# A change to a kernel

A Trainium2 kernel in Tile. Each change is traced through the code before it is run; then its result is given, and at the end why.

## The inputs

From the reference program:

~~~python
kernel_name = 'mk_prb_d1_jaxref_r4_f2f730'
~~~

The reference program's inputs, by name, type and shape:

~~~text
L0_attn_x: float32 [16, 512, 256]
L0_attn_Wq: float32 [256, 256]
L0_attn_Wk: float32 [256, 256]
L0_attn_Wv: float32 [256, 256]
L0_attn_Wo: float32 [256, 256]
L0_ffn_router_w: float32 [32, 256]
L0_ffn_router_bias: float32 [32]
L0_ffn_gate_w: float32 [32, 128, 256]
L0_ffn_up_w: float32 [32, 128, 256]
L0_ffn_down_w: float32 [32, 256, 128]
L0_ffn_sgate_w: float32 [512, 256]
L0_ffn_sup_w: float32 [512, 256]
L0_ffn_sdown_w: float32 [256, 512]
~~~

## The kernel

This version passes the check below. Parts that the changes do not touch are left out, as marked.

~~~python
from contextlib import ExitStack
import numpy as np
import concourse.bass as bass
import concourse.tile as tile
from concourse import mybir
from concourse._compat import with_exitstack
from concourse.ap import dram_disjoint_views
# ... lines 8 to 13 stand in the diff
ALU = mybir.AluOpType
AX = mybir.AxisListType
PSUM = bass.MemoryType.PSUM
DRAM = bass.MemoryType.DRAM
P = 128
B, S, D = 16, 512, 256
NT = S // P
T = B * NT
NH, DH, HP = 16, 16, 32
# ... lines 23 to 32 stand in the diff
LOWEST = -3e38
ROPE_BASE = 10000.0
LAG = 10
ROUNDS = B * 2 * 10
# ... lines 37 to 65 stand in the diff
    causal = const.tile([P, S], BF16, tag="causal", name="causal")
    nc.gpsimd.memset(causal, 0.0)
    nc.gpsimd.affine_select(
        out=causal[:, S - P :], in_=causal[:, S - P :], compare_op=ALU.is_ge, fill=MASKED, base=0,
        pattern=[[-1, P]], channel_multiplier=1,
    )
    junk = const.tile([P, S], BF16, tag="junk", name="junk")
    tri = const.tile([P, P], BF16, tag="tri", name="tri")
    ones = const.tile([P, P], BF16, tag="ones", name="ones")
    nc.gpsimd.memset(ones, 1.0)
    nc.gpsimd.affine_select(
        out=tri, in_=ones, compare_op=ALU.is_gt, fill=0.0, base=0,
        pattern=[[1, P]], channel_multiplier=-1,
# ... lines 79 to 85 left out
    sd_sb = const.tile([P, HS // P, D], F32, tag="sd", name="sd_sb")
    nc.scalar.dma_start(sg_sb, sg.rearrange("(c p) h -> p c h", p=P))
    nc.scalar.dma_start(su_sb, su.rearrange("(c p) h -> p c h", p=P))
    nc.scalar.dma_start(sd_sb, sd.rearrange("(c p) d -> p c d", p=P))
    wqkv_sb = const.tile([P, 2, 3 * D], F32, tag="wqkv", name="wqkv_sb")
    wo_sb = const.tile([P, 2, D], F32, tag="wo", name="wo_sb")
    rope_sb = const.tile([P, NT, 2, DH // 2], F32, tag="rope", name="rope_sb")
    nc.scalar.dma_start(wqkv_sb, wqkv.rearrange("(c p) e -> p c e", p=P))
# ... lines 94 to 130 stand in the diff
            for u, w in ((0, sg_sb), (1, su_sb)):
                for c in range(2):
                    nc.tensor.matmul(
                        ps[:, u, :], lhsT=w[:, c, m * P : (m + 1) * P], rhs=hold["xt"][:, c, :],
                        start=(c == 0), stop=(c == 1),
                    )
            glu(pool, hold["h"][:, m, :], ps, f"s{name}_{m}")
        def down():
            hold["py"] = bank([P, 2, D], f"psd_{name}")
            down_half(0)
        def down_half(il):
            for m in range(HS // P):
                nc.tensor.matmul(
# ... lines 144 to 174 stand in the diff
            if dn:
                out.append((1.7, dn[0]))
            if gu:
                out.append((1.7, gu[2]))
            if dn:
# ... lines 180 to 186 stand in the diff
    qk = [fixed.tile([P, 2 * NH, HP], F32, tag=f"qk{i}", name=f"qk{i}") for i in range(2)]
    va = [
        [fixed.tile([P, NH, HP], F32, tag=f"va{s}{i}", name=f"va{s}{i}") for i in range(NT)]
        for s in range(2)
    ]
    top = [
# ... lines 193 to 198 stand in the diff
            nc.gpsimd.memset(qk[i][:, NH:, DH : DH + 1], -1.0)
        for s in range(2):
            for i in range(NT):
                nc.gpsimd.memset(va[s][i], 0.0)
                nc.gpsimd.memset(va[s][i][:, :, DH : DH + 1], 1.0)
# ... lines 204 to 209 stand in the diff
        hot = big.tile([P, T, TOPK, E], BF16, tag="hot", name="hot")
        posr = big.tile([P, T, TOPK], F32, tag="posr", name="posr")
        cum = [big.tile([P, E], BF16, tag=f"cum{k}", name=f"cum{k}") for k in range(2)]
        nc.gpsimd.memset(cum[0], 0.0)
        power = big.tile([P, NT], F32, tag="power", name="power")
        nc.gpsimd.memset(power, -0.5)
        iota_e = big.tile([P, E], F32, tag="iota_e", name="iota_e")
        nc.gpsimd.iota(
# ... lines 218 to 243 stand in the diff
            for i in range(NT):
                nc.vector.bn_stats(bn[:, i, :], xin[b][:, i, :])
                nc.vector.bn_aggr(mv[:, i, :], bn[:, i, :])
            rs = work.tile([P, NT], F32, tag="rs", name=f"rs_{b}")
            nc.gpsimd.tensor_scalar_add(rs, mv[:, :, 1], EPS)
            nc.gpsimd.tensor_tensor(rs, rs, power, ALU.pow)
            xn = work.tile([P, NT, ROW], F32, tag="xn", name=f"xn_{b}", bufs=4)
            for i in range(NT):
                nc.gpsimd.tensor_scalar(
# ... lines 253 to 259 stand in the diff
            return xn
        def turn(b, xn):
            pool, tag = ((ps_q, "q"), (ps_k, "k"))[b % 2]
            pt = pool.tile([P, 2, S], F32, tag=tag, name=f"ptx_{b}")
            for c in range(2):
                for i in range(NT):
                    nc.tensor.transpose(
                        pt[:, c, i * P : (i + 1) * P], xn[:, i, c * P : (c + 1) * P], ident
                    )
            xts[b] = work.tile([P, 2, S], F32, tag="xt", name=f"xt_{b}")
# ... lines 270 to 276 stand in the diff
                    nc.tensor.matmul(
                        pl[i * E : (i + 1) * E, :], lhsT=rw_sb[:, c, :],
                        rhs=xts[b][:, c, i * P : (i + 1) * P],
                        start=(c == 0), stop=(c == 1), skip_group_check=True,
                    )
            lt = work.tile([P, P], F32, tag="lt", name=f"lt_{b}", bufs=2)
            nc.scalar.copy(lt, pl)
            logits[b] = lt
        def choose(b):
            ts = slice(b * NT, (b + 1) * NT)
# ... lines 287 to 305 left out
            wt = wts[b] = work.tile([P, NT, TOPK], F32, tag="wt", name=f"wt_{b}")
# ... lines 307 to 314 left out
            bf = before[b] = work.tile([P, NT, E], BF16, tag="before", name=f"before_{b}")
# ... lines 316 to 321 left out
        def rank(b):
            ts = slice(b * NT, (b + 1) * NT)
# ... lines 324 to 326 left out
            picked = work.tile([P, NT, TOPK, E], F32, tag="picked", name=f"picked_{b}", bufs=2)
            nc.vector.tensor_tensor(
                picked, hot[:, ts, :, :], pr.unsqueeze(2).to_broadcast([P, NT, TOPK, E]), ALU.mult
            )
            nc.vector.tensor_reduce(posr[:, ts, :], picked, AX.X, ALU.add)
            wt = wts.pop(b)
            ssum = work.tile([P, NT], F32, tag="ssum", name=f"ssum_{b}")
# ... lines 334 to 346 stand in the diff
            issue_stores()
            if it + 2 < B:
# ... lines 349 to 357 stand in the diff
                steps[b] = shared_steps(epool, b, 0, xts[b][:, :, : 2 * P], xin[b][:, 0:2, :])
                gu = steps[b][1]
            if it >= 3:
                dn = steps.pop(it - 3)[2]
            if gu:
                gu[0]()
            if 1 <= it < B + 1:
                turn(it - 1, xns[it - 1])
# ... lines 366 to 371 left out
            if 1 <= it < B + 1:
                route(it - 1)
            if gu:
                gu[2]()
            if 1 <= it < B + 1:
                choose(it - 1)
            if 2 <= it < B + 2:
                rank(it - 2)
# ... lines 380 to 402 stand in the diff
            iota_k.unsqueeze(1).to_broadcast([P, E, KMAX]),
            ALU.is_gt,
        )
        nblk = big.tile([P, E], F32, tag="nblk", name="nblk")
        nc.vector.tensor_reduce(nblk, over, AX.X, ALU.add)
        ends = [const.tile([P, E], F32, tag=f"ends{k}", name=f"ends{k}") for k in range(2)]
        nc.vector.tensor_copy(ends[0], nblk)
        end, nxt = ends
        step = 1
        while step < E:
            nc.vector.tensor_copy(nxt[:, :step], end[:, :step])
# ... lines 414 to 426 stand in the diff
            )
# ... lines 428 to 488 stand in the diff
            for c in range(BC):
                for dc in range(2):
                    nc.tensor.transpose(
                        pt[:, dc, c * P : (c + 1) * P], rows[:, c, dc * P : (dc + 1) * P], ident
                    )
            xt[n] = pool.tile([P, 2, BLK], F32, tag="xbt", name=f"xbt_{n}", bufs=3)
            nc.scalar.copy(xt[n], pt)
        def gate_up(n):
# ... lines 497 to 515 stand in the diff
            py = bank([P, BC, D], f"py_{n}")
# ... lines 517 to 523 stand in the diff
            yb = pool.tile([P, BC, D], F32, tag="yb", name=f"yb_{n}", bufs=3)
            weight = wrow.pop(n)
            for c in range(BC):
                nc.scalar.mul(yb[:, c, :], py[:, c, :], weight[:, c : c + 1])
            ybs[n] = yb
        def add_up(n):
            yb, rows = ybs.pop(n), xb.pop(n)
            for c in range(BC):
                nc.gpsimd.indirect_dma_start(
                    out=moe[c],
                    out_offset=bass.IndirectOffsetOnAxis(
                        ap=rows[:, c, ID_AT : ID_AT + 1].bitcast(I32), axis=0
                    ),
                    in_=yb[:, c, :], in_offset=None, compute_op=ALU.add,
                )
        def first(n):
            if n == -2:
                for k in range(3):
# ... lines 542 to 584 stand in the diff
                qts[b] = work.tile([P, NC, S], F32, tag="qt", name=f"qt_{b}")
            tok = slice(i * P, (i + 1) * P)
# ... lines 587 to 593 stand in the diff
            pq3 = pqk.rearrange("p (a e) -> p a e", e=half)
            tcos = work.tile([P, 4 * NH, half], F32, tag="tcos", name=f"tcos_{b}_{i}", bufs=1)
            tsin = work.tile([P, 4 * NH, half], F32, tag="tsin", name=f"tsin_{b}_{i}", bufs=1)
            for dst, s in ((tcos, 0), (tsin, 1)):
                nc.vector.tensor_tensor(
                    dst, pq3,
                    rope_sb[:, i, s, :].unsqueeze(1).to_broadcast([P, 4 * NH, half]),
                    ALU.mult,
# ... lines 602 to 604 left out
            nc.vector.tensor_tensor(
                qk[i % 2][:, :, :half], c4[:, :, 0, :], s4[:, :, 1, :], ALU.subtract
            )
            nc.vector.tensor_tensor(
                qk[i % 2][:, :, half:DH], c4[:, :, 1, :], s4[:, :, 0, :], ALU.add
            )
        def project_v(b, i):
            tok = slice(i * P, (i + 1) * P)
# ... lines 613 to 619 stand in the diff
        def turn(b, i, dst, h0):
            tok = slice(i * P, (i + 1) * P)
            pt = bank([P, NC, P], f"pt_{b}_{i}_{h0}")
            for c in range(NC):
# ... lines 624 to 629 left out
        def scores(r):
# ... lines 631 to 653 left out
            for n in range(max(len(job) for job in jobs)):
                for job in jobs:
                    if n < len(job):
                        dst, lhsT, rhs = job[n]
                        nc.tensor.matmul(dst, lhsT=lhsT, rhs=rhs, start=True, stop=True)
            if r < ROUNDS:
                for c, i, col in BLOCKS_Q[s // 2]:
                    n = (i + 1) * P
                    for h in range(2):
                        at = (g0 + h) * HP + DH
# ... lines 664 to 675 left out
        def cut():
            for pe, j in uncut:
                for _, _, col in BLOCKS_K[j]:
                    diag = pe[:, :, col : col + P]
                    nc.gpsimd.affine_select(
                        out=diag, in_=diag, compare_op=ALU.is_ge, fill=0.0, base=0,
                        pattern=[[0, 2], [1, P]], channel_multiplier=-1,
                    )
            uncut.clear()
        def maxima(b, p, c):
# ... lines 686 to 688 left out
            dst = qts[b][:, 2 * p + c, :]
            nc.vector.tensor_tensor(dst, dst, pt, ALU.add)
        pos_o = {}
        def values(b, p, c):
# ... lines 693 to 705 left out
        def normalized(b, p, c):
            oc = pos_o.pop((b, p, c))
            if c == 0:
                ots[b, p] = work.tile([P, NT, P], F32, tag="ot", name=f"ot_{b}_{p}")
# ... lines 710 to 715 left out
            nc.vector.tensor_tensor(
# ... lines 717 to 720 left out
                rs.unsqueeze(3).to_broadcast([P, NT, 4, DH]),
                ALU.mult,
            )
        def turned(b, p):
            ot = ots.pop((b, p))
            pt = bank([P, S], f"pto_{b}_{p}")
            for i in range(NT):
# ... lines 728 to 738 stand in the diff
                for c in range(2):
                    nc.tensor.matmul(
# ... lines 741 to 748 stand in the diff
        for b in range(B):
            for p in range(2):
# ... lines 751 to 763 stand in the diff
                    r = 20 * b + LAG + 1 + 2 * i
                    at(r, 1.75, lambda b=b, i=i: project(b + 1, i))
# ... lines 766 to 795 stand in the diff
            for cost, step in fill[:2]:
                step()
            del fill[:2]
# ... lines 799 to 836 stand in the diff
        bounds = {0: 0, R_MOE: 1, R_LAST: 2}
        ends = {0: R_MOE, 1: R_LAST, 2: ROUNDS + 6}
        for r in range(last):
            if r in bounds:
# ... lines 841 to 843 left out
                level = (sum(c for c, _ in state["fill"]) + sum(busy[r:until])) / (until - r)
# ... lines 845 to 849 left out
            owed = owed + level - busy[r] if r < ROUNDS + 6 else 1e9
            todo = list(events.get(r, []))
            while state["fill"] and owed > state["fill"][0][0] / 2:
                cost, step = state["fill"].pop(0)
                step()
                owed -= cost
                if todo:
# ... lines 857 to 866 stand in the diff
    import concourse.bacc as bacc
    from concourse.bass_utils import run_bass_kernel_spmd
    given = {k: np.asarray(v) for k, v in inputs.items()}
    def heads_first(name):
        return given[name].transpose(0, 2, 1).reshape(E, 2, P, H).transpose(0, 2, 1, 3).reshape(E, P, D)
    inv = (1.0 / ROPE_BASE ** (np.arange(0, DH, 2, dtype=np.float32) / DH)).astype(np.float32)
    angle = np.outer(np.arange(S, dtype=np.float32), inv)
    arrays = {
        "x": given["L0_attn_x"],
        "wqkv": np.concatenate([given[f"L0_attn_W{c}"].T for c in "qkv"], axis=1),
        "wo": given["L0_attn_Wo"].T,
        "rope": np.stack([np.cos(angle), np.sin(angle)], axis=1).astype(np.float32),
        "rw": given["L0_ffn_router_w"].T,
        "rb": given["L0_ffn_router_bias"],
        "wexp": np.concatenate(
            [
# ... lines 883 to 891 stand in the diff
    }
    arrays = {f"in_{k}": np.ascontiguousarray(v) for k, v in arrays.items()}
    nc = bacc.Bacc("TRN2", target_bir_lowering=False, num_devices=1)
    args = [
        nc.dram_tensor(k, v.shape, mybir.dt.from_np(v.dtype), kind="ExternalInput").ap()
# ... lines 897 to 902 left out
~~~

## The check

Each version is built for the chip and then run in the instruction-level simulator with its race detector on. The run must end, and the outputs must be finite and agree with the reference within bounds. A version can fail by a data race, a semaphore race, a deadlock, NaN or inf, wrong values, a read of memory that it has not written, or a refusal by the build. The simulator fills memory that was never written with NaN and refuses most reads of bytes that still belong to an earlier tile. Tile gives a tile its slot at its first write; tiles of one tag take their slots in the order in which the code first writes them, while other ready work may be reordered; a deadlock over slots is found when the kernel is built.

## Change 1, to the kernel above

~~~diff
--- before.py
+++ after.py
@@ -8,6 +8,7 @@
 from concourse.masks import make_identity
 F32 = mybir.dt.float32
 BF16 = mybir.dt.bfloat16
+F16 = mybir.dt.float16
 I32 = mybir.dt.int32
 U32 = mybir.dt.uint32
 AF = mybir.ActivationFunctionType
@@ -23,10 +24,12 @@
 NC = NH * HP // P
 E, H, TOPK = 32, 128, 4
 HS = H * TOPK
-BLK = 256
-BC = BLK // P
-NBLK = (B * S * TOPK + E * (BLK - 1)) // BLK
-KMAX = B * S // BLK
+HB = 128
+BLK, BC = 2 * HB, 2
+NBLK = -(-((B * S * TOPK + E * (HB - 1)) // HB) // 2)
+NJ = -(-NBLK // P)
+KMAX = B * S // HB
+XROWS = NBLK * BLK + E * HB
 NVIEWS = 8
 EPS = 1e-5
 MASKED = -1e30
@@ -37,29 +40,28 @@
 BLOCKS_Q = [[(0, 3, 0)], [(0, 2, 0), (0, 0, 384)], [(0, 1, 0), (1, 1, 256)], [(1, 3, 0)], [(1, 2, 0), (1, 0, 384)]]
 BLOCKS_K = [[(0, 0, 0)], [(0, 1, 0), (0, 3, 384)], [(0, 2, 0), (1, 2, 256)], [(1, 0, 0)], [(1, 1, 0), (1, 3, 384)]]
 PLACE_K = {(c, k): (j, col) for j, blocks in enumerate(BLOCKS_K) for c, k, col in blocks}
-SCATTER_EVERY = 7
-R_MOE = 114
-R_LAST = 298
-EARLY_SHARED = 28
-W_AT, E_AT, ID_AT, ROW = D, D + TOPK, D + 2 * TOPK, 272
+R_MOE = 110
+R_LAST = 290
+EARLY_SHARED = 26
+N_LATE = 2 * B - EARLY_SHARED
+W_AT, E_AT, ID_AT, ROW = D, D + TOPK, D + 2 * TOPK, D + 2 * TOPK + 1
 @with_exitstack
 def block_kernel(ctx: ExitStack, tc, x, wqkv, wo, rope, rw, rb, wexp, sg, su, sd, out):
     nc = tc.nc
     ctx.enter_context(tc.manual_schedule())
     const = ctx.enter_context(tc.tile_pool(name="const", bufs=1))
     dram = ctx.enter_context(tc.tile_pool(name="dram", bufs=1, space=DRAM))
-    xs = dram.tile([NBLK * BLK, ROW], F32, tag="xs", name="xs")
+    xs = dram.tile([XROWS, ROW], F32, tag="xs", name="xs")
     moe = [dram.tile([B * S + P, D], F32, tag=f"moe{c}", name=f"moe{c}") for c in range(BC)]
+    xt_d = dram.tile([B, P, 2, S], F32, tag="xt_d", name="xt_d")
     xn_d = dram.tile([B, P, NT, ROW], F32, tag="xn_d", name="xn_d")
-    xt_d = dram.tile([B, P, 2, S], F32, tag="xt_d", name="xt_d")
-    acc_d = dram.tile([B, 2, P, 2, D], F32, tag="acc_d", name="acc_d")
+    att_d = dram.tile([B, 2, P, 2, D], F32, tag="att_d", name="att_d")
     ps_q = ctx.enter_context(tc.tile_pool(name="ps_q", bufs=1, space=PSUM))
     ps_k = ctx.enter_context(tc.tile_pool(name="ps_k", bufs=1, space=PSUM))
     ps_o = ctx.enter_context(tc.tile_pool(name="ps_o", bufs=1, space=PSUM))
     psum = ctx.enter_context(tc.tile_pool(name="psum", bufs=3, space=PSUM))
     x_v = x.rearrange("b (i p) d -> b p i d", p=P)
     out_v = out.rearrange("b (i p) d -> b p i d", p=P)
-    xs_v = xs.rearrange("(n p c) d -> n p c d", p=P, c=BC)
     moe_v = [m[: B * S, :].rearrange("(b i p) d -> b p i d", b=B, p=P) for m in moe]
     ident = const.tile([P, P], F32, tag="ident", name="ident")
     make_identity(nc, ident)
@@ -94,37 +96,38 @@
     nc.scalar.dma_start(wo_sb, wo.rearrange("(c p) e -> p c e", p=P))
     nc.scalar.dma_start(rope_sb, rope.rearrange("(i p) s e -> p i s e", p=P))
     pos = const.tile([P, T, TOPK], I32, tag="pos", name="pos")
-    widx = const.tile([P, NBLK], I32, tag="widx", name="widx")
-    bexp = const.tile([P, NBLK], F32, tag="bexp", name="bexp")
+    gaps = const.tile([P, E], I32, tag="gaps", name="gaps")
+    where = const.tile([P, NJ, BC], I32, tag="where", name="where")
     def bank(shape, name):
         return psum.tile(shape, F32, tag="m", name=name)
-    added, open_sums, hooks, stores = {}, set(), {}, {}
-    def sum_so_far(b, i2):
-        while (b, i2) in open_sums:
-            hooks["go_on"]((b, i2))
-        open_sums.add((b, i2))
-        return acc_d[b, i2] if added.get((b, i2)) else x_v[b][:, 2 * i2 : 2 * i2 + 2, :]
-    def store_sum(b, i2, tile):
-        stores[b, i2] = tile
-    def issue_store(b, i2):
-        n = added[b, i2] = added.get((b, i2), 0) + 1
-        open_sums.discard((b, i2))
-        nc.sync.dma_start(
-            acc_d[b, i2] if n < 3 else out_v[b][:, 2 * i2 : 2 * i2 + 2, :], stores.pop((b, i2))
-        )
+    stores = []
+    def half(v, b, i2):
+        return v[b][:, 2 * i2 : 2 * i2 + 2, :]
     def issue_stores():
-        for key in list(stores):
-            issue_store(*key)
-    def shared_steps(pool, b, i2, xt=None, xr=None):
+        for dst, tile in stores:
+            nc.sync.dma_start(dst, tile)
+        stores.clear()
+    def load_sum(pool, user, b, i2, att=True):
+        parts = []
+        for k in range(BC + att):
+            tag = f"{user}{k}"
+            parts.append(
+                pool.tile([P, 2, D], F32, tag=tag, name=f"{tag}_{b}_{i2}", bufs=2 if k else 3)
+            )
+            nc.sync.dma_start(parts[k], half(moe_v[k], b, i2) if k < BC else att_d[b, i2])
+        return parts
+    def shared_steps(pool, b, i2, xt=None, xr=None, late=False):
         name = f"{b}_{i2}"
         hold = {"xt": xt, "xr": xr}
         def load():
             hold["xt"] = pool.tile([P, 2, 2 * P], F32, tag="sxt", name=f"sxt_{name}", bufs=3)
             nc.sync.dma_start(hold["xt"], xt_d[b][:, :, 2 * i2 * P : 2 * (i2 + 1) * P])
         def gate_up(m):
-            if m == 2 and hold["xr"] is None:
+            if m == 2 and late:
+                hold["parts"] = load_sum(pool, "late", b, i2)
+            elif m == 2 and hold["xr"] is None:
                 hold["xr"] = pool.tile([P, 2, D], F32, tag="sxr", name=f"sxr_{name}", bufs=3)
-                nc.sync.dma_start(hold["xr"], sum_so_far(b, i2))
+                nc.sync.dma_start(hold["xr"], half(x_v, b, i2))
             if m == 0:
                 hold["h"] = pool.tile([P, HS // P, 2 * P], F32, tag="hs", name=f"hs_{name}", bufs=2)
             ps = bank([P, 2, 2 * P], f"psgu_{name}_{m}")
@@ -144,31 +147,40 @@
                     hold["py"][:, il, :], lhsT=hold["h"][:, m, il * P : (il + 1) * P],
                     rhs=sd_sb[:, m, :], start=(m == 0), stop=(m == HS // P - 1),
                 )
+            if il == 0 and late:
+                hold["xr"], *parts = hold["parts"]
+                for part in parts:
+                    nc.vector.tensor_tensor(hold["xr"], hold["xr"], part, ALU.add)
             if il == 1:
                 nc.vector.tensor_tensor(hold["xr"], hold["xr"], hold["py"], ALU.add)
-                store_sum(b, i2, hold["xr"])
+                stores.append((half(out_v if late else moe_v[0], b, i2), hold["xr"]))
         return (
             load,
             [lambda m=m: gate_up(m) for m in range(HS // P)],
             [down, lambda: down_half(1)],
         )
     def glu(pool, dst, ps, name):
-        th = pool.tile([P, 2 * P], F32, tag="th", name=f"th_{name}", bufs=3)
+        th = pool.tile([P, 2 * P], F32, tag="th", name=f"th_{name}", bufs=2)
         nc.scalar.activation(th, ps[:, 0, :], AF.Tanh, scale=0.5)
-        gs = pool.tile([P, 2 * P], F32, tag="gs", name=f"gs_{name}", bufs=3)
+        gs = pool.tile([P, 2 * P], F32, tag="gs", name=f"gs_{name}", bufs=2)
         nc.vector.scalar_tensor_tensor(gs, th, 1.0, ps[:, 0, :], ALU.add, ALU.mult)
         nc.vector.scalar_tensor_tensor(dst, gs, 0.5, ps[:, 1, :], ALU.mult, ALU.mult)
-    def interleaved_shared(pool, halves):
-        made = [shared_steps(pool, *half) for half in halves]
-        out = []
+    def interleaved_shared(pool, halves, late=False):
+        made = [shared_steps(pool, b, i2, late=late) for b, i2 in halves]
+        out, first = [], []
+        def preload():
+            if not first:
+                first.append(True)
+                for m in range(min(2, len(made))):
+                    made[m][0]()
         for n in range(len(made) + 1):
             dn = made[n - 1][2] if n else []
             gu = made[n][1] if n < len(made) else []
             if gu:
                 def begin(n=n):
-                    for m in (0, 1) if n == 0 else (n + 1,):
-                        if m < len(made):
-                            made[m][0]()
+                    preload()
+                    if 0 < n < len(made) - 1:
+                        made[n + 1][0]()
                     made[n][1][0]()
                 out.append((1.7, begin))
                 out.append((1.7, gu[1]))
@@ -180,7 +192,7 @@
                 out.append((1.7, dn[1]))
             if gu:
                 out.append((1.7, gu[3]))
-        return out
+        return out, preload
     early = ctx.enter_context(ExitStack())
     epool = early.enter_context(tc.tile_pool(name="early", bufs=2, side="right"))
     fixed = ctx.enter_context(tc.tile_pool(name="afix", bufs=1))
@@ -193,6 +205,10 @@
         [fixed.tile([P, P], F32, tag=f"top{c}{i}", name=f"top{c}{i}") for i in range(NT)]
         for c in range(2)
     ]
+    axts = {}
+    def fetch(b):
+        axts[b] = fixed.tile([P, 2, S], F32, tag="axt", name=f"axt_{b}", bufs=1)
+        nc.sync.dma_start(axts[b], xt_d[b])
     def constant_parts():
         for i in range(2):
             nc.gpsimd.memset(qk[i], 0.0)
@@ -204,6 +220,33 @@
         for c in range(2):
             for i in range(NT):
                 nc.gpsimd.memset(top[c][i], 0.0)
+    ids = epool.tile([P, T + 1], I32, tag="ids", name="ids", bufs=1)
+    nc.gpsimd.iota(ids, pattern=[[P, T + 1]], base=0, channel_multiplier=1)
+    empty = epool.tile([P, ROW], F32, tag="empty", name="empty", bufs=1)
+    nc.vector.memset(empty, 0.0)
+    nc.gpsimd.tensor_copy(empty[:, ID_AT : ID_AT + 1].bitcast(I32), ids[:, T : T + 1])
+    none = epool.tile([P, 4 * D], F32, tag="none", name="none", bufs=1)
+    nc.vector.memset(none, 0.0)
+    views = dram_disjoint_views(xs, NVIEWS)
+    xns, waiting = {}, []
+    def reload(b):
+        xns[b] = epool.tile([P, NT, ROW], F32, tag="rows", name=f"rows_{b}", bufs=3)
+        nc.sync.dma_start(xns[b], xn_d[b])
+        waiting.extend(
+            (i * TOPK + j, pos[:, b * NT + i, j : j + 1], xns[b][:, i, :])
+            for i in range(NT) for j in range(TOPK)
+        )
+    def scatter(most):
+        for _ in range(min(most, len(waiting))):
+            n, index, row = waiting.pop(0)
+            nc.gpsimd.indirect_dma_start(
+                out=views[n % NVIEWS],
+                out_offset=bass.IndirectOffsetOnAxis(ap=index, axis=0),
+                in_=row,
+                in_offset=None,
+            )
+    def scatter_empty():
+        waiting.extend((e, gaps[:, e : e + 1], empty) for e in range(E))
     with ExitStack() as phase:
         big = phase.enter_context(tc.tile_pool(name="route", bufs=1))
         work = phase.enter_context(tc.tile_pool(name="lnwork", bufs=3))
@@ -218,26 +261,10 @@
             iota_e, pattern=[[1, E]], base=0, channel_multiplier=0,
             allow_small_or_imprecise_dtypes=True,
         )
-        ids = big.tile([P, T + 1], I32, tag="ids", name="ids")
-        nc.gpsimd.iota(ids, pattern=[[P, T + 1]], base=0, channel_multiplier=1)
-        empty = big.tile([P, 2, BC, ROW], F32, tag="empty", name="empty")
-        nc.vector.memset(empty, 0.0)
-        nc.gpsimd.tensor_copy(
-            empty[:, :, :, ID_AT].bitcast(I32),
-            ids[:, T : T + 1].unsqueeze(2).to_broadcast([P, 2, BC]),
-        )
-        zeros = list(range(0, NBLK, 2))
         xin, xts, chosen, before = {}, {}, {}, {}
         def load(b):
             xin[b] = work.tile([P, NT, D], F32, tag="xin", name=f"xin_{b}", bufs=6)
             nc.sync.dma_start(xin[b], x_v[b])
-        def clear(b):
-            for n in zeros[b * len(zeros) // B : (b + 1) * len(zeros) // B]:
-                m = min(2, NBLK - n)
-                nc.sync.dma_start(
-                    xs_v[n : n + m].rearrange("n p c d -> p n (c d)"),
-                    empty[:, :m].rearrange("p n c d -> p n (c d)"),
-                )
         def norm(b):
             bn = work.tile([P, NT, 6], F32, tag="bn", name=f"bn_{b}")
             mv = work.tile([P, NT, 2], F32, tag="mv", name=f"mv_{b}")
@@ -253,7 +280,6 @@
                     xn[:, i, :D], xin[b][:, i, :], mv[:, i, 0:1], rs[:, i : i + 1],
                     ALU.subtract, ALU.mult,
                 )
-            nc.gpsimd.memset(xn[:, :, ID_AT + 1 :], 0.0)
             nc.gpsimd.tensor_copy(
                 xn[:, :, ID_AT].bitcast(I32), ids[:, b * NT : (b + 1) * NT]
             )
@@ -270,7 +296,6 @@
             nc.scalar.copy(xts[b], pt)
             nc.scalar.dma_start(xt_d[b], xts[b])
         def route(b):
-            ts = slice(b * NT, (b + 1) * NT)
             pl = bank([P, P], f"pl_{b}")
             for c in range(2):
                 for i in range(NT):
@@ -334,13 +359,14 @@
             nc.vector.tensor_reduce(ssum, wt, AX.X, ALU.add)
             nc.vector.tensor_scalar_max(ssum, ssum, 1e-12)
             nc.vector.reciprocal(ssum, ssum)
-            xn = xns.pop(b)
             nc.vector.tensor_tensor(
-                xn[:, :, W_AT : W_AT + TOPK], wt,
+                xns[b][:, :, W_AT : W_AT + TOPK], wt,
                 ssum.unsqueeze(2).to_broadcast([P, NT, TOPK]), ALU.mult,
             )
-            nc.sync.dma_start(xn_d[b], xn)
-        xns, steps, logits, top8s, wts = {}, {}, {}, {}, {}
+            nc.sync.dma_start(xn_d[b], xns.pop(b))
+        steps, logits, top8s, wts = {}, {}, {}, {}
+        halves = [(b, 1) for b in [*range(N_LATE, B), *range(N_LATE)]]
+        fill, preload = interleaved_shared(epool, halves[:-N_LATE])
         for b in range(2):
             load(b)
         for it in range(B + 3):
@@ -349,9 +375,16 @@
                 load(it + 2)
             if it < B:
                 xns[it] = norm(it)
-                clear(it)
+                if it < N_LATE:
+                    nc.sync.dma_start(half(moe_v[0], it, 1), xin[it][:, 2:4, :])
             if it == B:
                 constant_parts()
+            if it == B + 1:
+                preload()
+                fetch(0)
+            if it == 1:
+                for n in range(T * TOPK, NBLK * BC):
+                    nc.sync.dma_start(xs[n * HB : (n + 1) * HB, :], empty)
             gu, dn = [], []
             if 2 <= it < B + 2:
                 b = it - 2
@@ -380,23 +413,18 @@
             if gu:
                 gu[3]()
         issue_stores()
-        n1 = EARLY_SHARED - B
-        halves = [(b, 1) for b in [*range(B - n1, B), *range(B - n1)]]
-        fill = interleaved_shared(epool, halves[:n1])
-        def fill_in(n):
-            for _, step in fill[:n]:
-                step()
-            del fill[:n]
+        for b in range(2):
+            reload(b)
         pc = bank([P, E], "pc")
         nc.tensor.matmul(pc, lhsT=ones, rhs=cum[B % 2], start=True, stop=True)
         total = big.tile([P, E], F32, tag="total", name="total")
         nc.vector.tensor_copy(total, pc)
         iota_k = big.tile([P, KMAX], F32, tag="iota_k", name="iota_k")
         nc.gpsimd.iota(
-            iota_k, pattern=[[BLK, KMAX]], base=0, channel_multiplier=0,
+            iota_k, pattern=[[HB, KMAX]], base=0, channel_multiplier=0,
             allow_small_or_imprecise_dtypes=True,
         )
-        over = big.tile([P, E, KMAX], F32, tag="over", name="over")
+        over = big.tile([P, E, KMAX], BF16, tag="over", name="over")
         nc.vector.tensor_tensor(
             over,
             total.unsqueeze(2).to_broadcast([P, E, KMAX]),
@@ -414,13 +442,15 @@
             nc.vector.tensor_tensor(nxt[:, step:], end[:, step:], end[:, : E - step], ALU.add)
             end, nxt = nxt, end
             step *= 2
-        first = big.tile([P, E], BF16, tag="first", name="first")
+        first = big.tile([P, E], F16, tag="first", name="first")
         nc.vector.tensor_tensor(first, end, nblk, ALU.subtract)
         q = T // 4
         for k in range(4):
-            fill_in(2)
+            for _, step in fill[:2]:
+                step()
+            del fill[:2]
             ts = slice(k * q, (k + 1) * q)
-            fp = work.tile([P, q * TOPK, E], BF16, tag="fp", name=f"fp{k}", bufs=1)
+            fp = work.tile([P, q * TOPK, E], F32, tag="fp", name=f"fp{k}", bufs=1)
             nc.vector.tensor_tensor(
                 fp, hot[:, ts, :, :].rearrange("p t j e -> p (t j) e"),
                 first.unsqueeze(1).to_broadcast([P, q * TOPK, E]), ALU.mult,
@@ -428,61 +458,72 @@
             fb = work.tile([P, q * TOPK], F32, tag="fb", name=f"fb{k}", bufs=2)
             nc.vector.tensor_reduce(fb, fp, AX.X, ALU.add)
             nc.vector.scalar_tensor_tensor(
-                fb, fb, float(BLK), posr[:, ts, :].rearrange("p t j -> p (t j)"),
+                fb, fb, float(HB), posr[:, ts, :].rearrange("p t j -> p (t j)"),
                 ALU.mult, ALU.add,
             )
             nc.vector.tensor_copy(pos[:, ts, :].rearrange("p t j -> p (t j)"), fb)
-    def block_experts():
-        iota_b = epool.tile([P, NBLK], F32, tag="iota_b", name="iota_b", bufs=1)
-        nc.gpsimd.iota(
-            iota_b, pattern=[[1, NBLK]], base=0, channel_multiplier=0,
-            allow_small_or_imprecise_dtypes=True,
-        )
-        iota_p = epool.tile([P, 1], F32, tag="iota_p", name="iota_p", bufs=1)
-        nc.gpsimd.iota(
-            iota_p, pattern=[[0, 1]], base=0, channel_multiplier=1,
-            allow_small_or_imprecise_dtypes=True,
-        )
-        third = NBLK // 3
-        def part(k):
-            bs = slice(k * third, (k + 1) * third)
-            past = epool.tile([P, third, E], F32, tag="past", name=f"past{k}", bufs=1)
+        nc.vector.scalar_tensor_tensor(total, first, float(HB), total, ALU.mult, ALU.add)
+        tokens_end = const.tile([P, E], F32, tag="tokens_end", name="tokens_end")
+        nc.vector.tensor_copy(tokens_end, total)
+    def block_tables():
+        def made(shape, name):
+            return epool.tile(shape, F32, tag=name, name=name, bufs=1)
+        iota_h, iota_r, iota_n = made([P, NJ * BC], "iota_h"), made([P, E], "iota_r"), made([P, 1], "iota_n")
+        for dst, pattern, base, k in (
+            (iota_h, [[BC * P, NJ], [1, BC]], 0, BC),
+            (iota_r, [[HB, E]], NBLK * BLK, 1),
+            (iota_n, [[0, 1]], -HB, 1),
+        ):
+            nc.gpsimd.iota(
+                dst.rearrange("p (j c) -> p j c", c=BC) if dst is iota_h else dst,
+                pattern=pattern, base=base, channel_multiplier=k,
+                allow_small_or_imprecise_dtypes=True,
+            )
+        def empty_rows():
+            at, is_empty = made([P, E], "at"), made([P, E], "is_empty")
+            nc.vector.tensor_scalar(at, end, float(HB), iota_n, ALU.mult, ALU.add)
+            nc.vector.tensor_tensor(is_empty, at, tokens_end, ALU.is_ge)
+            nc.vector.tensor_tensor(at, at, iota_r, ALU.subtract)
+            nc.vector.tensor_tensor(at, at, is_empty, ALU.mult)
+            nc.vector.tensor_tensor(at, at, iota_r, ALU.add)
+            nc.vector.tensor_copy(gaps, at)
+        def experts():
+            past = made([P, NJ * BC, E], "past")
             nc.vector.tensor_tensor(
                 past,
-                end.unsqueeze(1).to_broadcast([P, third, E]),
-                iota_b[:, bs].unsqueeze(2).to_broadcast([P, third, E]),
+                end.unsqueeze(1).to_broadcast([P, NJ * BC, E]),
+                iota_h.unsqueeze(2).to_broadcast([P, NJ * BC, E]),
                 ALU.is_le,
             )
-            nc.vector.tensor_reduce(bexp[:, bs], past, AX.X, ALU.add)
-        def result():
-            nc.vector.tensor_scalar_min(bexp, bexp, float(E - 1))
-            at = epool.tile([P, NBLK], F32, tag="at", name="at", bufs=1)
-            nc.vector.tensor_scalar(at, bexp, float(P), iota_p, ALU.mult, ALU.add)
-            nc.vector.tensor_copy(widx, at)
-        none = epool.tile([P, 4 * D], F32, tag="none", name="none", bufs=1)
-        nc.vector.memset(none, 0.0)
-        def clear(n):
-            for m in moe:
-                nc.sync.dma_start(
-                    m[n * 4 * P : min((n + 1) * 4 * P, B * S + P), :].rearrange(
-                        "(p r) d -> p (r d)", p=P
-                    ),
-                    none[:, : min(4, T + 1 - 4 * n) * D],
-                )
-        return (
-            [lambda k=k: part(k) for k in range(3)] + [result]
-            + [lambda n=n: clear(n) for n in range((T + 4) // 4)]
+            exp_h = made([P, NJ * BC], "exp_h")
+            nc.vector.tensor_reduce(exp_h, past, AX.X, ALU.add)
+            nc.vector.tensor_scalar_min(exp_h, exp_h, float(E - 1))
+            nc.vector.tensor_copy(where.rearrange("p j c -> p (j c)"), exp_h)
+        return [empty_rows, experts]
+    def on_sync(ap, most):
+        _, values = nc.values_load_multi_w_load_instructions(
+            ap, engines=[mybir.EngineType.SP], min_val=0, max_val=most,
+            skip_runtime_bounds_check_because="a count cut to the last expert's number",
+        )
+        return values
+    def clear(n):
+        m = moe[1] if n < T // 4 else moe[n - T // 4]
+        n = min(n, T // 4)
+        nc.sync.dma_start(
+            m[n * 4 * P : (n + 1) * 4 * P, :].rearrange("(p r) d -> p (r d)", p=P)
+            if n < T // 4 else m[T * P :, :],
+            none[:, : 4 * D if n < T // 4 else D],
         )
     def expert_steps(pool):
         w, xb, xt, ht, wrow, ybs = {}, {}, {}, {}, {}, {}
         def fetch(n):
-            w[n] = pool.tile([P, 3 * D], F32, tag="w", name=f"w_{n}", bufs=5)
-            nc.gpsimd.indirect_dma_start(
-                out=w[n], out_offset=None, in_=wexp,
-                in_offset=bass.IndirectOffsetOnAxis(ap=widx[:, n : n + 1], axis=0),
-            )
+            w[n] = pool.tile([P, BC, 3 * D + 1], F32, tag="w", name=f"w_{n}", bufs=5)
             xb[n] = pool.tile([P, BC, ROW], F32, tag="xb", name=f"xb_{n}", bufs=7)
-            nc.sync.dma_start(xb[n], xs_v[n])
+            for c, e in enumerate(on_sync(where[n % P : n % P + 1, n // P, :], E - 1)):
+                nc.sync.dma_start(w[n][:, c, :], wexp[bass.ds(e * P, P), :])
+            nc.sync.dma_start(
+                xb[n], xs[n * BLK : (n + 1) * BLK, :].rearrange("(c p) d -> p c d", p=P)
+            )
         def turned(n):
             pt = bank([P, 2, BLK], f"pxt_{n}")
             rows = xb[n]
@@ -497,19 +538,22 @@
             pg = bank([P, 2, BLK], f"pg_{n}")
             rows = xt.pop(n)
             for u in range(2):
-                for dc in range(2):
-                    at = (2 * u + dc) * H
-                    nc.tensor.matmul(
-                        pg[:, u, :], lhsT=w[n][:, at : at + H], rhs=rows[:, dc, :],
-                        start=(dc == 0), stop=(dc == 1),
-                    )
+                for c in range(BC):
+                    for dc in range(2):
+                        at = (2 * u + dc) * H
+                        nc.tensor.matmul(
+                            pg[:, u, c * HB : (c + 1) * HB], lhsT=w[n][:, c, at : at + H],
+                            rhs=rows[:, dc, c * HB : (c + 1) * HB],
+                            start=(dc == 0), stop=(dc == 1),
+                        )
             ht[n] = pool.tile([P, BLK], F32, tag="ht", name=f"ht_{n}", bufs=3)
             glu(pool, ht[n], pg, f"e{n}")
             four = pool.tile([P, BC, TOPK], F32, tag="four", name=f"four_{n}", bufs=2)
-            nc.vector.scalar_tensor_tensor(
-                four, xb[n][:, :, E_AT : E_AT + TOPK], bexp[:, n : n + 1],
-                xb[n][:, :, W_AT : W_AT + TOPK], ALU.is_equal, ALU.mult,
-            )
+            for c in range(BC):
+                nc.vector.scalar_tensor_tensor(
+                    four[:, c, :], xb[n][:, c, E_AT : E_AT + TOPK], w[n][:, c, 3 * D :],
+                    xb[n][:, c, W_AT : W_AT + TOPK], ALU.is_equal, ALU.mult,
+                )
             wrow[n] = pool.tile([P, BC], F32, tag="wrow", name=f"wrow_{n}", bufs=3)
             nc.vector.tensor_reduce(wrow[n], four, AX.X, ALU.add)
         def down(n):
@@ -517,7 +561,7 @@
             h = ht.pop(n)
             for c in range(BC):
                 nc.tensor.matmul(
-                    py[:, c, :], lhsT=h[:, c * P : (c + 1) * P], rhs=w[n][:, 2 * D :],
+                    py[:, c, :], lhsT=h[:, c * P : (c + 1) * P], rhs=w[n][:, c, 2 * D : 3 * D],
                     start=True, stop=True,
                 )
             w.pop(n)
@@ -542,43 +586,36 @@
                     fetch(k)
             elif 0 <= n + 3 < NBLK and n >= 0:
                 fetch(n + 3)
-            if 0 <= n - 2 < NBLK:
-                add_up(n - 2)
+            if 0 <= n - 3 < NBLK:
+                add_up(n - 3)
             if 0 <= n < NBLK:
                 gate_up(n)
         out = []
-        for n in range(-2, NBLK + 2):
+        for n in range(-2, NBLK + 3):
             out.append((1.75 if 0 <= n < NBLK else 0.0, lambda n=n: first(n)))
             if 0 <= n + 2 < NBLK:
                 out.append((0.45, lambda n=n: turned(n + 2)))
             if 0 <= n - 1 < NBLK:
                 out.append((0.9, lambda n=n: down(n - 1)))
         return out
-    def combine_steps(pool):
+    def combine_steps(pool, halves):
         held = {}
         def load(b, i2):
-            held[b, i2] = [
-                pool.tile([P, 2, D], F32, tag=f"c{k}", name=f"c{k}_{b}_{i2}", bufs=4)
-                for k in range(1 + BC)
-            ]
-            nc.sync.dma_start(held[b, i2][0], sum_so_far(b, i2))
-            for c in range(BC):
-                nc.sync.dma_start(held[b, i2][1 + c], moe_v[c][b][:, 2 * i2 : 2 * i2 + 2, :])
+            held[b, i2] = load_sum(pool, "sum", b, i2)
         def add(b, i2):
             xr, *parts = held.pop((b, i2))
             for part in parts:
                 nc.vector.tensor_tensor(xr, xr, part, ALU.add)
-            store_sum(b, i2, xr)
-        return [
-            (load if k == 0 else add, (b, i2))
-            for b in [*range(4, B - 2), *range(4), B - 2, B - 1] for i2 in range(2) for k in range(2)
-        ]
+            stores.append((half(out_v, b, i2), xr))
+        def step(n):
+            if n < len(halves):
+                load(*halves[n])
+            if n:
+                add(*halves[n - 1])
+        return [lambda n=n: step(n) for n in range(len(halves) + 1)]
     with ExitStack() as phase:
         work = phase.enter_context(tc.tile_pool(name="awork", bufs=2))
-        xts, kts, qts, ots, oTs, pes, xrs = {}, {}, {}, {}, {}, {}, {}
-        def fetch(b):
-            xts[b] = fixed.tile([P, 2, S], F32, tag="axt", name=f"axt_{b}", bufs=1)
-            nc.sync.dma_start(xts[b], xt_d[b])
+        kts, qts, ots, oTs, pes, xrs = {}, {}, {}, {}, {}, {}
         def project(b, i):
             if i == 0:
                 kts[b] = work.tile([P, NC, S], F32, tag="kt", name=f"kt_{b}")
@@ -587,7 +624,7 @@
             pqk = bank([P, 2 * D], f"pqk_{b}_{i}")
             for c in range(2):
                 nc.tensor.matmul(
-                    pqk, lhsT=xts[b][:, c, tok], rhs=wqkv_sb[:, c, : 2 * D],
+                    pqk, lhsT=axts[b][:, c, tok], rhs=wqkv_sb[:, c, : 2 * D],
                     start=(c == 0), stop=(c == 1),
                 )
             half = DH // 2
@@ -613,7 +650,7 @@
             pv = bank([P, D], f"pv_{b}_{i}")
             for c in range(2):
                 nc.tensor.matmul(
-                    pv, lhsT=xts[b][:, c, tok], rhs=wqkv_sb[:, c, 2 * D :],
+                    pv, lhsT=axts[b][:, c, tok], rhs=wqkv_sb[:, c, 2 * D :],
                     start=(c == 0), stop=(c == 1),
                 )
             nc.scalar.copy(va[b % 2][i][:, :, :DH], pv.rearrange("p (h e) -> p h e", e=DH))
@@ -728,11 +765,10 @@
                 nc.tensor.transpose(pt[:, i * P : (i + 1) * P], ot[:, i, :], ident)
             oTs[b, p] = work.tile([P, S], F32, tag="oT", name=f"oT_{b}_{p}", bufs=3)
             nc.scalar.copy(oTs[b, p], pt)
+        DIRECT = -(-(R_LAST + 3 - LAG - 21) // 20)
         def before_finish(b, i2):
-            xrs[b, i2] = work.tile([P, 2, D], F32, tag="xr", name=f"xr_{b}_{i2}")
-            nc.sync.dma_start(xrs[b, i2], sum_so_far(b, i2))
+            xrs[b, i2] = load_sum(state["tiles"], "last", b, i2, att=False)
         def finish(b, i2):
-            xr = xrs.pop((b, i2))
             pa = bank([P, 2, D], f"pa_{b}_{i2}")
             for il in range(2):
                 i = 2 * i2 + il
@@ -741,8 +777,15 @@
                         pa[:, il, :], lhsT=oTs[b, c][:, i * P : (i + 1) * P], rhs=wo_sb[:, c, :],
                         start=(c == 0), stop=(c == 1),
                     )
-            nc.vector.tensor_tensor(xr, xr, pa, ALU.add)
-            store_sum(b, i2, xr)
+            if b < DIRECT:
+                xr = work.tile([P, 2, D], F32, tag="xr", name=f"xr_{b}_{i2}")
+                nc.scalar.copy(xr, pa)
+                stores.append((att_d[b, i2], xr))
+            else:
+                xr, other = xrs.pop((b, i2))
+                nc.vector.tensor_tensor(xr, xr, other, ALU.add)
+                nc.vector.tensor_tensor(xr, xr, pa, ALU.add)
+                stores.append((half(out_v, b, i2), xr))
         events = {}
         def at(r, cost, step):
             events.setdefault(r, []).append((cost, step))
@@ -751,13 +794,14 @@
                 r = 20 * b + 10 * p
                 at(r + 7, 0.45, lambda b=b, p=p: maxima(b, p, 0))
                 at(r + 11, 0.45, lambda b=b, p=p: maxima(b, p, 1))
-                for c, rv in ((0, r + LAG + 6), (1, r + LAG + 10)):
+                for c, rv in ((0, r + LAG + 7), (1, r + LAG + 11)):
                     at(rv, 2.3, lambda b=b, p=p, c=c: values(b, p, c))
                     at(rv + 1, 0.45, lambda b=b, p=p, c=c: normalized(b, p, c))
-                at(r + LAG + 12, 0.45, lambda b=b, p=p: turned(b, p))
+                at(r + LAG + 13, 0.45, lambda b=b, p=p: turned(b, p))
             for i2 in range(2):
-                at(20 * b + LAG + 21 + i2, 0.0, lambda b=b, i2=i2: before_finish(b, i2))
-                at(20 * b + LAG + 23 + i2, 1.75, lambda b=b, i2=i2: finish(b, i2))
+                if b >= DIRECT:
+                    at(20 * b + LAG + 21 + i2, 0.0, lambda b=b, i2=i2: before_finish(b, i2))
+                at(20 * b + LAG + 24 + i2, 1.75, lambda b=b, i2=i2: finish(b, i2))
             if b + 1 < B:
                 at(20 * b + 7, 0.0, lambda b=b: fetch(b + 1))
                 for i in range(NT):
@@ -766,30 +810,19 @@
                     at(r, 0.9, lambda b=b, i=i: project_v(b + 1, i))
                     at(r + 1, 0.45, lambda b=b, i=i: turn(b + 1, i, qts, 0))
                     at(r + 1, 0.45, lambda b=b, i=i: turn(b + 1, i, kts, NH))
-        for k, step in enumerate(block_experts()):
-            at(2 * k + 1 if k < 4 else 5 * k - 10, 0.0, step)
-        views = dram_disjoint_views(xs, NVIEWS)
-        def scatter(b, part):
-            if part == 0:
-                rows[b] = epool.tile([P, NT, ROW], F32, tag="rows", name=f"rows_{b}", bufs=3)
-                nc.gpsimd.dma_start(rows[b], xn_d[b])
-                return
-            i = part - 1
-            for j in range(TOPK):
-                t = b * NT + i
-                nc.gpsimd.indirect_dma_start(
-                    out=views[(t * TOPK + j) % NVIEWS],
-                    out_offset=bass.IndirectOffsetOnAxis(ap=pos[:, t, j : j + 1], axis=0),
-                    in_=rows[b][:, i, :],
-                    in_offset=None,
-                )
-        rows = {}
-        for b in range(B):
-            at(max(0, SCATTER_EVERY * (b - 1)), 0.0, lambda b=b: scatter(b, 0))
-            for i in range(NT):
-                at(SCATTER_EVERY * b + i * SCATTER_EVERY // NT, 0.0, lambda b=b, i=i: scatter(b, i + 1))
-        fetch(0)
-        done = 0
+        for k, step in enumerate(block_tables()):
+            at(1 + k, 0.0, step)
+        at(2, 0.0, scatter_empty)
+        for n in range(T // 4 + 2):
+            at(6 + 2 * n, 0.0, lambda n=n: clear(n))
+        rows_in_all = B * NT * TOPK + E
+        for b in range(2, B):
+            at((b - 2) * (R_MOE - 2) * TOPK * NT // rows_in_all, 0.0, lambda b=b: reload(b))
+        gone = 0
+        for r in range(R_MOE - 2):
+            n = (r + 1) * rows_in_all // (R_MOE - 2) - gone
+            at(r, 0.0, lambda n=n: scatter(n))
+            gone += n
         for i in range(NT):
             project(0, i)
             project_v(0, i)
@@ -799,38 +832,26 @@
             turn(0, i, qts, 0)
             turn(0, i, kts, NH)
         state = {"stage": 0, "fill": fill, "pool": None, "combine": []}
-        half_way = []
-        def combine():
-            ready = list(half_way)
-            half_way.clear()
-            if state["combine"] and state["combine"][0][1] not in open_sums:
-                load, key = state["combine"].pop(0)
-                load(*key)
-                half_way.append(state["combine"].pop(0))
-            for add, key in ready:
-                add(*key)
-        def go_on(key):
-            if key in stores:
-                issue_store(*key)
-            elif any(k == key for _, k in half_way) or not state["fill"]:
-                combine()
-            else:
-                state["fill"].pop(0)[1]()
-        hooks["go_on"] = go_on
         def begin(stage):
             for _, step in state["fill"]:
                 step()
             issue_stores()
+            if stage == 1:
+                scatter(len(waiting))
             (early if stage == 1 else state["pool"]).close()
             state["pool"] = ExitStack()
             pool = state["pool"].enter_context(
                 tc.tile_pool(name=f"fill{stage}", bufs=2, side="right")
             )
+            state["tiles"] = pool
             if stage == 1:
                 state["fill"] = expert_steps(pool)
             else:
-                state["fill"] = interleaved_shared(pool, halves[n1:])
-                state["combine"] = combine_steps(pool)
+                state["fill"], _ = interleaved_shared(pool, halves[-N_LATE:], late=True)
+                state["combine"] = combine_steps(
+                    pool,
+                    [(b, i2) for b in range(DIRECT) for i2 in range(2) if (b, i2) not in halves[-N_LATE:]],
+                )
             state["stage"] = stage
         last = ROUNDS + LAG + 16
         busy = [sum(c for c, _ in events.get(r, [])) + 1.3 * (r < ROUNDS + LAG) for r in range(last)]
@@ -857,10 +878,10 @@
                     todo.pop(0)[1]()
             for _, step in todo:
                 step()
-            if state["stage"] == 2:
-                for _ in range(2 if r < ROUNDS + LAG else 2 * B):
-                    combine()
-                    issue_stores()
+            if state["combine"] and (r - R_LAST) % 2 == 0:
+                state["combine"].pop(0)()
+        for step in state["combine"]:
+            step()
         issue_stores()
         state["pool"].close()
 def kernel(**inputs):
@@ -883,9 +904,10 @@
                 heads_first("L0_ffn_gate_w"),
                 heads_first("L0_ffn_up_w"),
                 given["L0_ffn_down_w"].transpose(0, 2, 1),
+                np.broadcast_to(np.arange(E, dtype=np.float32)[:, None, None], (E, P, 1)),
             ],
             axis=2,
-        ).reshape(E * P, 3 * D),
+        ).reshape(E * P, 3 * D + 1),
         "sg": given["L0_ffn_sgate_w"].T,
         "su": given["L0_ffn_sup_w"].T,
         "sd": given["L0_ffn_sdown_w"].T,
~~~

### Trace

1. Hunks in order.
   - Constants: HB=128, BLK=256. NBLK: (32768+4064)//128=287, halved upward to 144. NJ=2, KMAX=64, XROWS=36864+4096=40960. R_MOE=110, R_LAST=290, N_LATE=6, ROW=265.
   - DRAM: `xs` grows in rows and `att_d` replaces `acc_d`. Tables `gaps` and `where` replace `widx` and `bexp`.
   - Sums: `stores` becomes a list and `load_sum` is new. Shared steps gain `late`; `th` and `gs` drop to 2 bufs.
   - Early pool: `ids`, `empty`, `none`, `views`, `reload`, `scatter` and the `waiting` queue; the `axt` fetch uses the pool `fixed`.
   - Routing: `xs` blocks 256..287 cleared; `first` is F16, `fp` F32, `over` BF16; `tokens_end` added.
   - `block_tables`, `clear`, and an expert fetch through SP registers.
   - Expert matmuls per half block, `add_up` one step later, `combine_steps` rewritten.
   - Attention: `DIRECT`, later events, paced `scatter` and `reload`, `begin`, and an expert-number column in `wexp`.

2. Are all `xs` rows written before the block reads? The sum of ceil(count/128) is at least 256 and at most 287. Blocks 256..287 are covered by `for n in range(T * TOPK, NBLK * BC)`. Rows past an expert's count lie in its last half block. There `at`=128·end+p-128, and `is_ge` against `tokens_end`=128·first+count selects them. An expert with count 0 has at < tokens_end and goes to the spare row 36864+128e+p. The largest spare row is 40959, inside XROWS. Closed.

3. Do the numbers stay exact? `first` reaches 287, which F16 holds exactly and BF16 would not. `fp` is F32. Row numbers stay below 40960, exact in F32. `over` holds only 0 and 1. Closed.

4. Does `where` name the right half block? `iota_h` is 256j+c+2p; for n=128j+p that is 2n+c. For n=143, partition 15, j=1, it gives 286 and 287. The read `where[n % P : n % P + 1, n // P, :]` matches. The weight slice e·128 with width 769 fits `wexp`, reshaped to `3 * D + 1` columns.

5. Can an accumulating scatter repeat a token? The Trainium skill on DMA says indices must be unique within one DMA. Each half block belongs to one expert, so a token appears once. Empty rows carry id 8192+p on their own partition. Unique, so closed.

6. Do the sums add up? (b,0) for 16 batches and (b,1) for b=6..15 make 26 early halves, written to `moe_v[0]` as x plus shared. (b,1) for b=0..5 receive x in `moe_v[0]` and add the shared part late. `clear` covers `moe[1]` for n=0..15, the spare rows of `moe[0]` at 16 and of `moe[1]` at 17. DIRECT=ceil(262/20)=14; batches 14 and 15 first load at r=311, after stage 2 begins. `combine` takes 28-6=22 halves. Every half is output once.

7. Is the gate weight on the right scalar? `w[n][:, c, 3 * D :]` is [P,1] F32 in SBUF, written by the same DMA as the weights. It is read in `gate_up`, before `w.pop(n)` in `down`. Legal and live.

8. Do the new sum pools fit their slots? `load(*halves[n])` precedes `add(*halves[n - 1])`, two live against 3 and 2 bufs. `last0` and `last1` hold two live. `sxt` has 3 bufs with at most two loaded ahead. These close.

9. Does `rows` with `bufs=3` fit the new pacing? `rows_in_all`=256+32=288. `reload(b)` runs at r=(b-2)·108·16/288=6(b-2). After round r, (r+1)·288//108 entries are gone, 16 per six rounds. `reload(0)` and `reload(1)` run beforehand and `reload(2)` at r=0, so the queue holds b0, b1, b2 at positions 0..47. At r=2 `scatter_empty` appends 32 entries at positions 48..79. `reload(3)` at r=6 gives positions 80..95.

10. Running the slots by hand.
    - r=6: 16 gone, rows_0 is finished, rows_3 takes its slot.
    - r=12: 32 gone, rows_4 takes rows_1's.
    - r=18: 48 gone, rows_5 takes rows_2's.
    - r=24: 64 gone, all further ones being empties. `reload(6)` needs a slot while rows_3, rows_4 and rows_5 are held. The first read of rows_3 is position 80, about r=30, and the last is position 95, in r=35.

    So the first write of rows_6 precedes, in code order, every scatter that must release rows_3. The overlap persists: `reload(b)` is 24 rounds before the first scatter of b, four batches ahead against three slots.

11. Could the engines pass each other there? The load of rows_6 is on SP and the scatters are on GpSimd. Behind that load on SP stands `fetch(2)` at r=27. On TensorE `project(2, 0)` at r=31 reads `axts[2]`. `scores` of rounds 32..35 are behind it, and `cut` on GpSimd at rounds 33..35 needs the results of rounds 32..34 before the rest of the rows_3 scatters in r=35. The cycle is rows_6 load, rows_3 scatters, `cut`, scores, `project`, `fetch(2)`, rows_6 load. It closes if the order written is kept, and `tc.manual_schedule()` opens the kernel. Reordering `fetch(2)` ahead would break the cycle. The printed lines do not show that freedom.

12. Do other places rest on unseen lines? `values` moves one round later while the exponent tiles' `bufs` is left out. `views` is now made before the clears of `xs`; what orders a view after a later write of `xs` is not printed. Neither decides.

13. Weighing: routing arithmetic, indices and sums hold. The firm finding is the rows slot cycle: 32 empty entries ahead of rows_3 make a fourth live tile in a three-slot tag. It would be met at build, before any data race or value error. The remaining doubt is how freely the order may be changed. The forecast is a deadlock over slots.

Verdict before the run: it deadlocks (chance of passing: 40 in 100).

### Result

The version deadlocked.

~~~text
DeadlockException: Deadlock detected!
Tile rows_6_3619 (needed by I-3620, InstDMACopy from kernel.py::234) is waiting for a slot of tag 'rows' of pool 'early' (bufs=3); all of that tag's slots are held by rows_3_2943, rows_4_3144, rows_5_3410.
If the tiles on a line above must be live at the same time, raise bufs= for their tag or give some of them another tag.
  line 922, in kernel: with tile.TileContext(nc) as tc:
~~~

## Trying a fix

Steps 9 to 11 found it: `rows_6` waits at r=24 on `rows_3`, `rows_4` and `rows_5`, behind the 32 empties. With a fourth buffer, `reload(7)` at r=30 still meets `rows_3` to `rows_6`, all unread. The empties must queue after `reload(15)`.

~~~diff
--- before.py
+++ after.py
@@ -813,5 +813,4 @@
         for k, step in enumerate(block_tables()):
             at(1 + k, 0.0, step)
-        at(2, 0.0, scatter_empty)
         for n in range(T // 4 + 2):
             at(6 + 2 * n, 0.0, lambda n=n: clear(n))
@@ -819,4 +818,5 @@
         for b in range(2, B):
             at((b - 2) * (R_MOE - 2) * TOPK * NT // rows_in_all, 0.0, lambda b=b: reload(b))
+        at((B - 2) * (R_MOE - 2) * TOPK * NT // rows_in_all, 0.0, scatter_empty)
         gone = 0
         for r in range(R_MOE - 2):
~~~

`reload(b)` stands at r=6(b-2), where 16(b-2) entries are gone, so `rows_{b-3}` is finished just before its slot is needed. The empties join at r=84 and leave by r=107, within 288 entries; no tile is added. Scheduling may now expose another slot fault, the order between `views` and the earlier clears of `xs`, or a fault in the register-addressed weight loads. The rows arithmetic is exact, so those hidden faults are the main doubt. Chance of passing: 73 in 100.

The patched version passed the check.

The run confirms the rows cure in the simulator (it was not run on a chip): live tiles now fit three slots. Nothing of the change is lost; empties only scatter later. "The empties must queue after `reload(15)`" is too strong: after `reload(12)` at r=60, `rows_12` would still precede them and the later slots would free in time. Delaying the reloads behind the empties is another possible place, not run. The fourth buffer was not run either; by the same count a fifth would free each slot in time, if the pool has room for it.

## Why change 1 failed

A tile takes its slot at its first write; the check states this. That the slot stays held until the tile's last reader agrees with the holders the message names. Before the change, `scatter(b, 0)` loaded rows one batch ahead, at 7(b-1), of scatters beginning at 7b. No empties shared that schedule, so two batches fitted three slots.

On a chip. The build stops while the instructions are being ordered, so no program exists and nothing reaches a chip.

The trace in hindsight. The forecast of a deadlock over slots was right, and steps 9 and 10 decided it.

One number in step 3 is false. Step 3 says "`first` reaches 287"; it is `end` less `nblk`, and its maximum is 286, because an empty last expert caps `end` at 286, and a last expert with tokens takes at least one half block off 287. The conclusion about F16 stands.

Step 11 rests on left-out lines: most of `scores` and the call of `cut` are not printed, and the message names no such engine chain. Step 12 also rests on left-out lines. Its doubts about `values` and about `views` preceding the clears are in the patched version too, so the check settles them, the one about `views` in the simulator only.

To carry over. When a change alters the order or the pace of a FIFO whose consumption frees a pool's slots, number the queue positions and compare each new tile's first write with the last read of the tile whose slot it needs. A write placed ahead of that read deadlocks if the read in turn waits on work held behind the write.
